# A change to a kernel

A Trainium2 kernel in raw Bass. Each change is traced through the code before it is run; then its result is given, and at the end why.

## The inputs

From the reference program:

~~~python
kernel_name = 'mk_early_fusion_embed_d1_tok_img1024_r4_1e73f5'
~~~

The reference program's inputs, by name, type and shape:

~~~text
x: float32 [8, 64, 256, 4]
x_txt: int32 [8, 128]
L0_tok_Wq_w: float32 [64, 64]
L0_tok_Wq_b: float32 [64]
L0_tok_Wk_w: float32 [64, 64]
L0_tok_Wk_b: float32 [64]
L0_tok_Wv_w: float32 [64, 64]
L0_tok_Wv_b: float32 [64]
L0_tok_w_bias: float32 [256, 256]
L0_tok_out_w: float32 [256, 256]
L0_tok_out_b: float32 [256]
L0_tok_ln_g: float32 [256]
L0_tok_ln_b: float32 [256]
L0_tok_local_mask: bool [256, 256]
L0_txt_emb: float32 [8000, 256]
L0_txt_Wq: float32 [4, 256, 256]
L0_txt_Wk: float32 [4, 256, 256]
L0_txt_Wv: float32 [4, 256, 256]
L0_txt_Wc: float32 [4, 256, 256]
L0_txt_W1: float32 [4, 256, 1024]
L0_txt_b1: float32 [4, 1024]
L0_txt_W2: float32 [4, 1024, 256]
L0_txt_b2: float32 [4, 256]
L0_txt_g1: float32 [4, 256]
L0_txt_be1: float32 [4, 256]
L0_txt_g2: float32 [4, 256]
L0_txt_be2: float32 [4, 256]
L0_attn_attention_mask: int32 [4, 1024]
L0_attn_Wq: float32 [256, 256]
L0_attn_bq: float32 [256]
L0_attn_Wqa: float32 [256, 256]
L0_attn_bqa: float32 [256]
L0_attn_Wk: float32 [256, 256]
L0_attn_bk: float32 [256]
L0_attn_Wka: float32 [256, 256]
L0_attn_bka: float32 [256]
L0_attn_Wv: float32 [256, 256]
L0_attn_bv: float32 [256]
L0_attn_gamma: float32 [256]
L0_attn_beta: float32 [256]
L0_ffn_w_g: float32 [256, 8]
L0_ffn_c_fc: float32 [8, 256, 1024]
L0_ffn_c_proj: float32 [8, 1024, 256]
~~~

## The kernel

This version passes the check below. Parts that the changes do not touch are left out, as marked.

~~~python
import concourse.bass as bass
from concourse import mybir
from contextlib import ExitStack
F32 = mybir.dt.float32
I32 = mybir.dt.int32
U32 = mybir.dt.uint32
U8 = mybir.dt.uint8
BF16 = mybir.dt.bfloat16
F32R = mybir.dt.float32r
ACT = mybir.ActivationFunctionType
ALU = mybir.AluOpType
AX = mybir.AxisListType
P = 128
B, F, L_TOK, HT = 8, 64, 256, 4
D = 256
DC = D // P
L_TXT = 128
VOCAB, H, KD, M, LAYERS = 8000, 16, 16, 1024, 4
MC = M // P
TPB = (L_TOK + L_TXT) // P
NT = B * TPB
E, TOPK = 8, 2
N = NT * P
# ... lines 24 to 26 left out
CT = 120
CTN = CAP // CT
HALF = CAP // 2
EPS = 1e-5
START = 64
# ... lines 32 to 49 left out
def program(nc, a, out):
    with ExitStack() as ctx:
        def sb(name, shape, dt=F32):
            return ctx.enter_context(nc.sbuf_tensor(name, shape, dt))
# ... lines 54 to 65 left out
        ps = ctx.enter_context(nc.psum_tensor("banks", [P, 8, 512], F32))
# ... lines 67 to 69 left out
        s["acc"] = nc.dram_tensor("mixed_rows", [N + P, D], F32, kind="Internal").ap()
# ... lines 71 to 134 left out
def load_text_layer(sp, s, lay, p):
# ... lines 136 to 138 left out
    for i, n in enumerate(("Wq", "Wk", "Wv")):
        sp.dma_start(w["qkv"][:, :, i, :], at(n)[bass.ds(lay, 1)].rearrange("o (c p) n -> p (o c) n", p=P)).then_inc(done, 16)
    sp.dma_start(w["wc"][:], at("Wc")[bass.ds(lay, 1)].rearrange("o (c p) n -> p (o c) n", p=P)).then_inc(done, 16)
    sp.dma_start(w["w1"][:], at("W1")[bass.ds(lay, 1)].rearrange("o (c p) n -> p (o c) n", p=P)).then_inc(done, 16)
    sp.dma_start(w["w2"][:], at("W2")[bass.ds(lay, 1)].rearrange("o (c p) n -> p (o c) n", p=P)).then_inc(done, 16)
    for i, n in enumerate(("b2", "g1", "be1", "g2", "be2")):
        sp.dma_start(w["vec"][:, i, :], at(n)[bass.ds(lay, 1), :].to_broadcast([P, D])).then_inc(done, 16)
    sp.dma_start(w["b1"][:], at("b1")[bass.ds(lay, 1), :].rearrange("o (c p) -> p (o c)", p=P), allow_slow_non_contiguous=True).then_inc(done, 16)
# ... lines 147 to 157 left out
def load_expert(sp, s, e):
    a, g, WS = s["a"], s["expert_phase"], s["expert_w"]["WS"]
    sp.dma_start(WS[:, 0, :].rearrange("p (c n) -> p c n", c=DC), a["L0_ffn_c_fc"][bass.ds(e, 1)].rearrange("o (c p) n -> p (o c) n", p=P)).then_inc(g["ew_loaded0"], 16)
    sp.dma_start(WS[:, 1, :].rearrange("p (c n) -> p c n", c=MC), a["L0_ffn_c_proj"][bass.ds(e, 1)].rearrange("o (c p) n -> p (o c) n", p=P)).then_inc(g["ew_loaded1"], 16)
def tok_phase(s, made):
# ... lines 163 to 169 left out
    nc, a, K, ident, Hs, ps, sb = s["nc"], s["a"], s["K"], s["ident"], s["Hs"], s["ps"], s["sb"]
    wraw = sb("tok_wraw", [F, 3, F])
    WT = sb("tok_wt", [F + 1, HT, 4 * F])
# ... lines 173 to 193 left out
    with blk:
        @blk.sync
        def _(sp):
# ... lines 197 to 202 left out
            for i, n in enumerate(("L0_tok_Wq_b", "L0_tok_Wk_b", "L0_tok_Wv_b")):
                sp.dma_start(WT[F:F + 1, :, i * F:(i + 1) * F], a[n].rearrange("(o h n) -> o h n", o=1, h=1).to_broadcast([1, HT, F])).then_inc(g["tb_load"], 16)
            sp.dma_start(WT[F:F + 1, :, 3 * F:], a["L0_tok_out_b"].rearrange("(o h n) -> o h n", o=1, n=F)).then_inc(g["tb_load"], 16)
# ... lines 206 to 215 left out
        def _(pool):
# ... lines 217 to 219 left out
            for b in range(B):
                pool.indirect_dma_start(out=Hs[:, b * TPB + 2, :], out_offset=None, in_=a["L0_txt_emb"],
                                        in_offset=bass.IndirectOffsetOnAxis(ap=ids[:, b:b + 1], axis=0)).then_inc(txt["sw_emb"], 16)
# ... lines 223 to 226 left out
        def _(pe):
            def project(t, lt):
# ... lines 229 to 232 left out
                for h in range(HT):
                    last = nc.tensor.matmul(ps[:, 2 * lt + h // 2, (h % 2) * 256:(h % 2) * 256 + 256],
                                            xv[:, h, lt * P:(lt + 1) * P], WT[:, h, :], start=True, stop=True)
# ... lines 236 to 248 left out
            def out_project(t, tt):
                pe.wait_ge(g["yt_done"], START + 2 * t + tt + 1)
                pe.wait_ge(g["tz_scaled"], START + 2 * t + tt)
                for c in range(DC):
                    last = nc.tensor.matmul(ps[:, 7, 0:D], YT[:, tt, c, :], ow[:, c, :], start=(c == 0), stop=(c == DC - 1))
                last.then_inc(g["o_done"], 1)
# ... lines 255 to 270 left out
            for t in range(B):
# ... lines 272 to 276 left out
                out_project(t, 0)
                if t + 1 < B:
                    mix(t + 1, 0)
                out_project(t, 1)
# ... lines 281 to 283 left out
        def _(act):
            def exps(t, lt):
                u = t % 2
                if lt == 0:
                    act.wait_ge(g["mix_done"], START + 2 * t - 2)
                    act.wait_ge(g["tz_scaled"], START + 2 * t - 2)
                act.wait_ge(g["proj_done"], START + 2 * t + lt + 1)
                v = ps[:, 2 * lt:2 * lt + 2, :].rearrange("p b (h f) -> p (b h) f", f=256)
                nc.scalar.activation(EK[:, u, lt, D:2 * D].rearrange("p (h f) -> p h f", f=F), v[:, :, F:2 * F], ACT.Exp)
                nc.scalar.activation(EQ[:, u, lt, :].rearrange("p (h f) -> p h f", f=F), v[:, :, 0:F], ACT.Exp, scale=-1.0)
                nc.scalar.activation(XR[:, u, lt, :].rearrange("p (h f) -> p h f", f=F), v[:, :, 3 * F:4 * F], ACT.Copy).then_inc(g["tokact_done"], 1)
# ... lines 295 to 302 left out
            for lt in range(2):
                exps(0, lt)
            for t in range(B):
                if t + 1 < B:
                    exps(t + 1, 0)
                    exps(t + 1, 1)
# ... lines 309 to 311 left out
        def _(dve):
            ch = Chain(dve, g["tok_chain"])
            ch.begin(0)
            def weigh(t, lt):
# ... lines 316 to 318 left out
                nc.vector.tensor_tensor(out=EK[:, u, lt, 0:D].rearrange("p (h f) -> p h f", f=F), in0=v[:, :, 2 * F:3 * F],
                                        in1=EK[:, u, lt, D:2 * D].rearrange("p (h f) -> p h f", f=F), op=ALU.mult).then_inc(g["ekv_done"], 1)
            def gate(t, tt):
                dve.wait_ge(g["mix_done"], START + 2 * t + tt + 1)
                dve.wait_ge(g["yt_tr"], START + 2 * t + tt - 1)
                ch.link(nc.vector.scalar_tensor_tensor(out=DEN[:, tt, :], in0=EQ[:, t % 2, tt, :], scalar=1.0, in1=ps[:, 4 + tt, D:2 * D], op0=ALU.add, op1=ALU.mult))
                ch.link(nc.vector.reciprocal(DEN[:, tt, :], DEN[:, tt, :]))
                nc.vector.tensor_tensor(out=Y[:, tt, :], in0=ps[:, 4 + tt, 0:D], in1=DEN[:, tt, :], op=ALU.mult).then_inc(g["y_done"], 1)
            def residual(t, tt):
                u = t % 2
                dve.wait_ge(g["o_done"], START + 2 * t + tt + 1)
                nc.vector.tensor_tensor(out=Z[:, u, tt, :], in0=ps[:, 7, 0:D], in1=XR[:, u, tt, :], op=ALU.add).then_inc(g["tz_scaled"], 1)
# ... lines 331 to 334 left out
                if tt == 1:
                    nc.vector.tensor_scalar(out=VE[:, u, :], in0=MV[:, u, :, 1], scalar1=EPS, scalar2=None, op0=ALU.add).then_inc(g["tvar_done"], 1)
            def norm(t, tt):
# ... lines 338 to 342 left out
                ch.link(nc.vector.tensor_scalar(out=z, in0=z, scalar1=MV[:, u, tt, 0:1], scalar2=RS[:, u, tt:tt + 1], op0=ALU.subtract, op1=ALU.mult))
                ch.link(nc.vector.tensor_tensor(out=z, in0=z, in1=gb[:, 0, :], op=ALU.mult))
                nc.vector.tensor_tensor(out=Hst(Hs, t * TPB + tt), in0=z, in1=gb[:, 1, :], op=ALU.add).then_inc(g["tok_out"], 1)
            dve.wait_ge(g["tm_load"], START + 32)
            nc.vector.tensor_tensor(out=wb[:], in0=wb[:], in1=msk[:].bitcast(U8), op=ALU.mult).then_inc(g["tw_mask"], 1)
            dve.wait_ge(s["consts_loaded"], 16)
            dve.wait_ge(g["tw_tr"], START + 1)
            for h in range(HT):
                nc.vector.tensor_copy(WT[0:F, h, 0:3 * F], ps[0:F, 0, 0:3 * F]).then_inc(g["tw_ready"], 1)
            nc.vector.tensor_copy(WT[0:F, :, 3 * F:], ident[0:F, None, 0:F].to_broadcast([F, HT, F])).then_inc(g["tw_ready"], 1)
# ... lines 353 to 359 left out
            ic.link(nc.vector.tensor_scalar(out=idn[:], in0=idf[:], scalar1=0.0, scalar2=float(VOCAB), op0=ALU.is_lt, op1=ALU.mult))
            ic.link(nc.vector.tensor_tensor(out=idf[:], in0=idf[:], in1=idn[:], op=ALU.add))
# ... lines 362 to 377 left out
def txt_phase(s, made):
    sem = s["sem"]
    if made is None:
        names = ["ids_loaded", "ids_chain", "ids_ready", "sw_emb", "emb_ready", "w_loaded0", "w_loaded1", "aids_ready", "ones_set",
                 "h_tr", "ht_done", "qk_mm", "q_done", "q2_done", "k_done", "k2_done", "v_mm", "v_done", "s_mm", "shift_done", "shift_tr", "shiftT_done", "strips_mm",
                 "st_mm", "exp_done", "pv_mm", "heads_read", "heads_done", "wc_mm", "z1_done", "var1_done", "rstd1_done", "h1_done", "h1b_done",
                 "h1_tr", "h1t_done", "ff1_mm", "ff1_done", "ff2_mm", "z2_done", "var2_done", "rstd2_done", "txt_out",
# ... lines 385 to 387 left out
    nc, a, K, ident, Hs, ps, sb = s["nc"], s["a"], s["K"], s["ident"], s["Hs"], s["ps"], s["sb"]
    G = 4
    NS = 8
    STEPS = 2 * LAYERS
# ... lines 392 to 409 left out
    H1B = sb("h1_b2", [P, 2, G, D])
    h1T = sb("h1T", [P, DC, G * P])
    F1T = sb("ff1T", [P, MC, G * P])
    ST = sb("txt_st", [P, 2, G, 6])
    MV = sb("txt_mv", [P, 2, G, 2])
# ... lines 415 to 421 stand in the diff
        return W[(t // 2) % 2]
    def weights_in(eng, t):
        if t % 2 == 0:
            lay = t // 2
            eng.wait_ge(g[f"w_loaded{lay % 2}"], START + 192 * (lay // 2) + 192)
    blk = nc.Block()
    with blk:
# ... lines 429 to 435 left out
        def _(pool):
# ... lines 437 to 441 left out
            def add_b2(t, j):
# ... lines 443 to 445 left out
                nc.gpsimd.tensor_tensor(out=H1B[:, t % 2, j, :], in0=Z[:, j, :], in1=w_of(t)["vec"][:, 0, :], op=ALU.add).then_inc(g["h1b_done"], 1)
            def rstd2(t, j):
                if t < 0:
                    return
                pool.wait_ge(g["var2_done"], START + G * t + j + 1)
# ... lines 451 to 465 stand in the diff
            for j in range(G):
                rstd2(STEPS - 1, j)
        @blk.tensor
        def _(pe):
            def h_columns(t, j):
# ... lines 471 to 478 left out
            def v_rows(t, j):
# ... lines 480 to 483 left out
                for c in range(DC):
                    last = nc.tensor.matmul(ps[:, BV[j % 2], 0:D], hT[:, c, j * P:(j + 1) * P], w_of(t)["qkv"][:, c, 2, :], start=(c == 0), stop=(c == DC - 1))
                last.then_inc(g["v_mm"], 1)
            def k_columns(t, dc):
                if dc == 0:
                    pe.wait_ge(g["v_done"], START + G * t + G)
                    pe.wait_ge(g["ht_done"], START + G * t + G)
                    if t > 0:
                        pe.wait_ge(g["exp_done"], START + 2 * NS * t)
                for c in range(DC):
                    last = nc.tensor.matmul(ps[:, BB + dc, :], w_of(t)["qkv"][:, c, 1, dc * P:(dc + 1) * P], hT[:, c, :], start=(c == 0), stop=(c == DC - 1))
                last.then_inc(g["qk_mm"], 1)
            def q_columns(t, dc):
                for c in range(DC):
                    last = nc.tensor.matmul(ps[:, BD[dc], :], w_of(t)["qkv"][:, c, 0, dc * P:(dc + 1) * P], hT[:, c, :], start=(c == 0), stop=(c == DC - 1))
                last.then_inc(g["qk_mm"], 1)
            def score(t, sl, i):
                j, c, r = sl // 2, sl % 2, 32 * i
                return nc.tensor.matmul(ps[:, BA + i % 2, (i // 2) * 256:(i // 2 + 1) * 256], QT[r:r + 32, c, j * P:(j + 1) * P],
# ... lines 503 to 525 left out
            def shift_columns(t, sl):
                pe.wait_ge(g["shift_done"], START + NS * t + sl + 1)
                nc.tensor.transpose(ps[:, BA, 0:P // 2].bitcast(BF16), NMP[:].rearrange("p b r -> p (b r)"), identB[:]).then_inc(g["shift_tr"], 1)
            def slot(t, sl):
                n = NS * t + sl
                pe.wait_ge(g["shiftT_done"], START + n + 1)
                if sl < 2:
                    pe.wait_ge(g["q2_done"], START + 2 * t + sl + 1)
                if sl == 0:
                    pe.wait_ge(g["k2_done"], START + 2 * t + 2)
                    pe.wait_ge(g["k_done"], START + 2 * t + 2)
                else:
                    pe.wait_ge(g["exp_done"], START + 2 * n)
                for i in (0, 1):
                    score_by_key(t, sl, i)
                if sl + 1 < NS:
                    scores_upper(t, sl + 1)
                for i in (0, 1):
                    last = shift(t, sl, i)
                last.then_inc(g["strips_mm"], 1)
                if sl > 0:
                    values(t, sl - 1)
                pe.wait_ge(g["strips_mm"], START + n + t + 2)
                if sl + 1 < NS:
                    scores_lower(t, sl + 1)
                for i in (2, 3):
                    score_by_key(t, sl, i)
                for i in (2, 3):
                    shift(t, sl, i).then_inc(g["st_mm"], 1)
# ... lines 555 to 566 left out
            def out_project(t, j):
                pe.wait_ge(g["heads_done"], START + G * t + j + 1)
                pe.wait_ge(g["h1t_done"], START + G * t + j)
                for c in range(DC):
                    last = nc.tensor.matmul(ps[:, BE, 0:D], OT[:, c, :], w_of(t)["wc"][:, c, :], start=(c == 0), stop=(c == DC - 1))
                last.then_inc(g["wc_mm"], 1)
            def h1_columns(t, j):
                pe.wait_ge(g["h1_done"], START + G * t + j + 1)
                for c in range(DC):
                    last = nc.tensor.transpose(ps[:, BE, D + c * P:D + (c + 1) * P], Z[:, j, c * P:(c + 1) * P], ident)
                last.then_inc(g["h1_tr"], 1)
            def up(t, m):
                if t < 0:
                    return
                if m < 2:
                    pe.wait_ge(g["q2_done"], START + 2 * (t + 1) + m + 1 if t + 1 < STEPS else START + 2 * STEPS)
                if m == 0:
                    pe.wait_ge(g["h1t_done"], START + G * t + G)
                if m >= 2:
                    pe.wait_ge(g["ff1_done"], START + MC * t + m - 1)
                for c in range(DC):
                    last = nc.tensor.matmul(ps[:, BD[m % 2], :], w_of(t)["w1"][:, c, m * P:(m + 1) * P], h1T[:, c, :], start=(c == 0), stop=(c == DC - 1))
                last.then_inc(g["ff1_mm"], 1)
# ... lines 590 to 597 stand in the diff
                    last = nc.tensor.matmul(ps[:, BD[j % 2], 0:D], F1T[:, m, j * P:(j + 1) * P], w_of(t)["w2"][:, m, :], start=(m == 0), stop=(m == MC - 1))
                if part == 1:
                    last.then_inc(g["ff2_mm"], 1)
            pe.wait_ge(g["emb_ready"], START + 1)
            pe.wait_ge(g["aids_ready"], START + 1 + DC)
# ... lines 603 to 607 left out
            k_columns(0, 0)
            q_columns(0, 0)
            k_columns(0, 1)
            scores_upper(0, 0)
            q_columns(0, 1)
# ... lines 613 to 674 stand in the diff
                    scores_lower(t + 1, 0)
                h1_columns(t, 3)
            for m in range(MC):
                up(STEPS - 1, m)
            for j in range(G):
                down(STEPS - 1, j, 0)
                down(STEPS - 1, j, 1)
        @blk.scalar
        def _(act):
# ... lines 684 to 686 left out
            def v_out(t, j):
                act.wait_ge(g["v_mm"], START + G * t + j + 1)
                nc.scalar.activation(VA[:, t % 2, j, :, 0:KD], ps[:, BV[j % 2], 0:D].rearrange("p (h k) -> p h k", k=KD), ACT.Copy).then_inc(g["v_done"], 1)
# ... lines 690 to 696 left out
            def shift_out(t, sl):
                act.wait_ge(g["shift_tr"], START + NS * t + sl + 1)
                for e in range(2):
                    last = nc.scalar.activation(NMT[:, sl % 2, e, :], ps[:, BA, 0:P // 2].bitcast(BF16), ACT.Copy, scale=K[:, C_ME + e:C_ME + e + 1])
                last.then_inc(g["shiftT_done"], 1)
            def exps(t, sl):
                n = NS * t + sl
                for x in range(2):
                    act.wait_ge(g["st_mm"], START + 2 * n + x + 1)
                    nc.scalar.activation(PR[:, n % 2, x, :], ps[:, BB + x, :], ACT.Exp).then_inc(g["exp_done"], 1)
            def h1_out(t, j):
                act.wait_ge(g["h1_tr"], START + G * t + j + 1)
                nc.scalar.activation(h1T[:, :, j * P:(j + 1) * P], ps[:, BE, D:2 * D].rearrange("p (c l) -> p c l", c=DC), ACT.Copy).then_inc(g["h1t_done"], 1)
            def relu(t, m):
                if t < 0:
                    return
                act.wait_ge(g["ff1_mm"], START + MC * t + m + 1)
                nc.scalar.activation(F1T[:, m, :], ps[:, BD[m % 2], :], ACT.Relu, bias=w_of(t)["b1"][:, m:m + 1]).then_inc(g["ff1_done"], 1)
# ... lines 715 to 718 left out
            for dc in range(DC):
                q_out(0, dc)
            for dc in range(DC):
                q_masked(0, dc)
            for t in range(STEPS):
# ... lines 724 to 744 stand in the diff
                shift_out(t, 5)
                h1_out(t, 0)
# ... lines 747 to 760 stand in the diff
                    v_out(t + 1, 2)
                    v_out(t + 1, 3)
                h1_out(t, 2)
                if more:
                    q_out(t + 1, 0)
                    q_masked(t + 1, 0)
                    q_out(t + 1, 1)
                h1_out(t, 3)
                if more:
                    q_masked(t + 1, 1)
            for m in range(MC):
                relu(STEPS - 1, m)
        @blk.vector
        def _(dve):
# ... lines 775 to 780 left out
            nc.vector.tensor_tensor(out=hv, in0=hv, in1=K[:, None, C_PE:C_PE + D].to_broadcast([P, B, D]), op=ALU.add).then_inc(g["emb_ready"], 1)
            ch = Chain(dve, g["txt_chain"])
            ch.begin(0)
            def k_out(t, dc):
                dve.wait_ge(g["qk_mm"], START + 4 * t + 2 * dc + 1)
                kt = ps[:, BB + dc, :].rearrange("p (g l) -> p g l", g=G)
                for e in range(2):
                    last = nc.vector.tensor_scalar(out=K2[:, dc, :, e, :], in0=kt, scalar1=K[:, C_EO + e:C_EO + e + 1], scalar2=None, op0=ALU.mult)
# ... lines 789 to 791 left out
            def row_max(t, sl):
                c = sl % 2
                dve.wait_ge(g["s_mm"], START + NS * t + sl + 1)
                ch.link(nc.vector.tensor_reduce(out=NM[:], in_=ps[:, BA:BA + 2, :].rearrange("p b (i l) -> p (b i) l", i=4), op=ALU.max, axis=AX.X, negate=True))
# ... lines 796 to 799 left out
            def heads_out(t, j):
                dve.wait_ge(g["pv_mm"], START + NS * t + 2 * j + 2)
                nc.vector.transpose(T1[:].rearrange("p a l -> p (a l)"), ps[:, BC, :]).then_inc(g["heads_read"], 1)
                dve.wait_ge(g["heads_read"], START + G * t + j + 1)
                ch.link(nc.vector.reciprocal(RC[:], T1[:, :, KD]))
                ch.link(nc.vector.tensor_tensor(out=T2[:], in0=T1[:, :, 0:KD], in1=RC[:, :, None].to_broadcast([P, 16, KD]), op=ALU.mult))
                dve.wait_ge(g["wc_mm"], START + G * t + j)
                nc.vector.transpose(OT[:].rearrange("p c l -> p (c l)"), T2[:].rearrange("p a k -> p (a k)")).then_inc(g["heads_done"], 1)
            def stats(z, i, j, t, count):
# ... lines 809 to 811 left out
                nc.vector.tensor_scalar(out=VE[:, i, j:j + 1], in0=MV[:, i, j, 1:2], scalar1=EPS, scalar2=None, op0=ALU.add).then_inc(g[count], 1)
            def norm(z, i, j, ga, be, to, count):
                ch.link(nc.vector.tensor_scalar(out=z, in0=z, scalar1=MV[:, i, j, 0:1], scalar2=RS[:, i, j:j + 1], op0=ALU.subtract, op1=ALU.mult))
                ch.link(nc.vector.tensor_tensor(out=z, in0=z, in1=ga, op=ALU.mult))
                nc.vector.tensor_tensor(out=to, in0=z, in1=be, op=ALU.add).then_inc(g[count], 1)
            def residual1(t, j):
# ... lines 818 to 820 left out
                nc.vector.tensor_tensor(out=Z[:, j, :], in0=ps[:, BE, 0:D], in1=Hst(Hs, tile_of(t, j)), op=ALU.add).then_inc(g["z1_done"], 1)
# ... lines 822 to 826 left out
            def residual2(t, j):
                if t < 0:
                    return
                dve.wait_ge(g["ff2_mm"], START + G * t + j + 1)
                dve.wait_ge(g["h1b_done"], START + G * t + j + 1)
                z = H1B[:, t % 2, j, :]
                nc.vector.tensor_tensor(out=z, in0=ps[:, BD[j % 2], 0:D], in1=z, op=ALU.add).then_inc(g["z2_done"], 1)
                dve.wait_ge(g["z2_done"], START + G * t + j + 1)
                stats(z, 1, j, t, "var2_done")
            def norm2(t, j):
                if t < 0:
                    return
                dve.wait_ge(g["rstd2_done"], START + G * t + j + 1)
                norm(H1B[:, t % 2, j, :], 1, j, w_of(t)["vec"][:, 3, :], w_of(t)["vec"][:, 4, :], Hst(Hs, tile_of(t, j)), "txt_out")
# ... lines 841 to 844 left out
            k_plain(0, 1)
            for t in range(STEPS):
                u = t - 1
                weights_in(dve, t)
                row_max(t, 1)
# ... lines 850 to 876 stand in the diff
                residual1(t, 3)
                if more:
                    k_plain(t + 1, 0)
                norm1(t, 3)
                if more:
# ... lines 882 to 884 left out
            for j in range(G):
                residual2(STEPS - 1, j)
                if j:
                    norm2(STEPS - 1, j - 1)
            norm2(STEPS - 1, G - 1)
GROUPS = ((0, 1), (2, 3), (4, 5), (6,), (7,))
ROW = D + 4
C_TOK, C_IDX, C_W0, C_W1 = D, D + 1, D + 2, D + 3
def mid_phase(s, made):
# ... lines 894 to 903 left out
    nc, a, K, ident, Hs, ps, sb = s["nc"], s["a"], s["K"], s["ident"], s["Hs"], s["ps"], s["sb"]
# ... lines 905 to 963 left out
    SI = sb("scatter_at", [P, NT, TOPK], I32)
# ... lines 965 to 982 left out
    with blk:
        @blk.sync
        def _(sp):
# ... lines 986 to 990 left out
            sp.dma_start(s["acc"][N:N + P, :], Z0[:, 0, 0:D]).then_inc(g["acc_filled"], 16)
            for n in range(NT):
                sp.wait_ge(g["attn_out"], START + n + 1)
                sp.dma_start(s["acc"][n * P:(n + 1) * P, :], Hs[:, n, :]).then_inc(g["acc_filled"], 16)
            sp.wait_ge(g["acc_filled"], START + 16 * (NT + 1))
        @blk.gpsimd
        def _(pool):
# ... lines 998 to 1003 left out
            def scatter(i, k, tiles):
# ... lines 1005 to 1008 left out
                for n in tiles:
                    pool.indirect_dma_start(out=s["xd"], out_offset=bass.IndirectOffsetOnAxis(ap=SI[:, n, k:k + 1], axis=0),
# ... lines 1011 to 1276 left out
        def _(dve):
# ... lines 1278 to 1281 left out
            def stats1(b):
# ... lines 1283 to 1292 left out
                nc.vector.tensor_scalar(out=VE[:, u, :], in0=MV[:, u, :, 1], scalar1=1.0 + EPS, scalar2=EPS * EPS, op0=ALU.mult, op1=ALU.add).then_inc(g["avar_done"], 1)
            def shift1(b):
                u = b % 2
                dve.wait_ge(g["arstd_done"], START + b + 1)
                nc.vector.scalar_tensor_tensor(out=SH[:, u, :], in0=MV[:, u, :, 0], scalar=-1.0, in1=RS[:, u, :], op0=ALU.mult, op1=ALU.mult).then_inc(g["shift1_done"], 1)
            def row_max1(n):
# ... lines 1299 to 1301 left out
                nc.vector.tensor_reduce(out=NM[:, 0, j:j + 1], in_=ps[:, B_QA[n % 2], D:2 * D], op=ALU.max, axis=AX.X, negate=True).then_inc(g["max1_done"], 1)
            def weigh_q(n):
# ... lines 1304 to 1308 left out
                nc.vector.scalar_tensor_tensor(out=WQ[:, j, :], in0=E1[:, j, :], scalar=RC[:, 0, j:j + 1], in1=ps[:, B_QA[n % 2], 0:D], op0=ALU.mult, op1=ALU.mult).then_inc(g["wq_done"], 1)
            def mix(n):
# ... lines 1311 to 1313 left out
                nc.vector.tensor_tensor(out=Mx[:, j, :], in0=ps[:, sum_bank(n, 0), 0:D], in1=KV[:, b % 2, j, 0:D], op=ALU.mult).then_inc(g["m_done"], 1)
            def row_max2(n):
                j = n % TPB
                dve.wait_ge(g["klog_mm"], START + n + 1)
                nc.vector.tensor_reduce(out=NM[:, 1, j:j + 1], in_=ps[:, sum_bank(n, 1), 0:D], op=ALU.max, axis=AX.X, negate=True).then_inc(g["max2_done"], 1)
            def weigh_k(n):
# ... lines 1320 to 1322 left out
                nc.vector.scalar_tensor_tensor(out=KW[:, j, :], in0=E2[:, j, :], scalar=RC[:, 1, j:j + 1], in1=Mx[:, j, :], op0=ALU.mult, op1=ALU.mult).then_inc(g["kw_done"], 1)
            def add_out(n):
                b, j = n // TPB, n % TPB
                dve.wait_ge(g["cum2_mm"], START + n + 1)
                nc.vector.tensor_tensor(out=TM[:, j, :], in0=ps[:, sum_bank(n, 2), 0:D], in1=KV[:, b % 2, j, D:2 * D], op=ALU.mult).then_inc(g["tm_done"], 1)
            def add_rows(n):
                dve.wait_ge(g["tm_done"], START + n + 1)
                nc.vector.tensor_tensor(out=Hst(Hs, n), in0=TM[:, n % TPB, :], in1=Hst(Hs, n), op=ALU.add).then_inc(g["attn_out"], 1)
            def stats3(b):
# ... lines 1332 to 1341 left out
                nc.vector.tensor_scalar(out=VE3[:], in0=MV3[:, :, 1], scalar1=EPS, scalar2=None, op0=ALU.add).then_inc(g["var3_done"], 1)
            def shift3(b):
                dve.wait_ge(g["rstd3_done"], START + b + 1)
                nc.vector.scalar_tensor_tensor(out=SH3[:], in0=MV3[:, :, 0], scalar=-1.0, in1=RS3[:], op0=ALU.mult, op1=ALU.mult).then_inc(g["shift3_done"], 1)
            def picks(i):
# ... lines 1347 to 1351 left out
                for k in range(TOPK):
                    top = TP[:, k, 0:nt]
                    index = X3[:, t0:t0 + nt, C_IDX] if k == 0 else ix
                    ch.link(nc.vector.tensor_reduce(out=top, in_=lg, op=ALU.max, axis=AX.X))
                    ch.link(nc.vector.tensor_tensor(out=eq, in0=lg, in1=top[:, :, None].to_broadcast([P, nt, E]), op=ALU.is_equal))
                    ch.link(nc.vector.tensor_tensor(out=eq, in0=eq, in1=rev, op=ALU.mult))
                    ch.link(nc.vector.tensor_reduce(out=index, in_=eq, op=ALU.max, axis=AX.X))
                    ch.link(nc.vector.tensor_tensor(out=oh[:, :, k, :], in0=rev, in1=index[:, :, None].to_broadcast([P, nt, E]), op=ALU.is_equal))
                    if k == 0:
                        ch.link(nc.vector.tensor_scalar(out=eq, in0=oh[:, :, 0, :], scalar1=-1.0, scalar2=1.0, op0=ALU.mult, op1=ALU.add))
                        ch.link(nc.vector.tensor_tensor(out=lg, in0=lg, in1=eq, op=ALU.mult))
                        ch.link(nc.vector.scalar_tensor_tensor(out=lg, in0=oh[:, :, 0, :], scalar=-3e38, in1=lg, op0=ALU.mult, op1=ALU.add))
# ... lines 1364 to 1366 left out
                for j in range(nt):
                    ch.link(nc.vector.tensor_tensor(out=CUM[:, j + 1, :, :].rearrange("p k e -> p (k e)"), in0=CUM[:, j, :, :].rearrange("p k e -> p (k e)"),
                                                    in1=oh[:, j, :, :].rearrange("p k e -> p (k e)"), op=ALU.add))
# ... lines 1370 to 1372 left out
            def weights(i):
                nt, t0 = TPB * len(GROUPS[i]), tiles_before(i)
                dve.wait_ge(g["gap_exp"], START + i + 1)
                ch.link(nc.vector.tensor_scalar(out=W1P[:, 0:nt], in0=GAP[:, 0:nt], scalar1=1.0, scalar2=None, op0=ALU.add))
                ch.link(nc.vector.reciprocal(X3[:, t0:t0 + nt, C_W0], W1P[:, 0:nt]))
                ch.link(nc.vector.tensor_tensor(out=X3[:, t0:t0 + nt, C_W1], in0=X3[:, t0:t0 + nt, C_W0], in1=GAP[:, 0:nt], op=ALU.mult))
            def slots(i):
# ... lines 1380 to 1388 left out
                nc.vector.tensor_tensor(out=at[:, :, 0, :], in0=inc[:, :, 0, :], in1=base[:, None, 0:E].to_broadcast([P, nt, E]), op=ALU.add)
                nc.vector.tensor_tensor(out=at[:, :, 1, :], in0=base[:, None, E:2 * E].to_broadcast([P, nt, E]), in1=inc[:, :, 1, :], op=ALU.subtract)
                ch.link(nc.vector.tensor_tensor(out=rk[:, :, 1, :], in0=inc[:, :, 1, :], in1=TOT[:, None, :].to_broadcast([P, nt, E]), op=ALU.add))
                nc.vector.sem_inc(g["ranks_read"], 1)
                flat = lambda x: x.rearrange("p t k e -> p (t k e)")
                ch.link(nc.vector.scalar_tensor_tensor(out=flat(ko), in0=flat(rk), scalar=float(CAP), in1=flat(OH[:, 0:nt, :, :]), op0=ALU.is_lt, op1=ALU.mult))
                ch.link(nc.vector.tensor_tensor(out=flat(at), in0=flat(at), in1=flat(ko), op=ALU.mult))
                nc.vector.tensor_reduce(out=kept, in_=ko, op=ALU.add, axis=AX.X)
                ch.link(nc.vector.tensor_reduce(out=sl, in_=at, op=ALU.add, axis=AX.X))
                trash = K[:, C_TRASH + TOPK * t0:C_TRASH + TOPK * (t0 + nt)].rearrange("p (t k) -> p t k", k=TOPK)
                ch.link(nc.vector.scalar_tensor_tensor(out=kept, in0=kept, scalar=-1.0, in1=trash, op0=ALU.add, op1=ALU.mult))
# ... lines 1400 to 1408 left out
            for c in range(DC):
                nc.vector.tensor_scalar(out=BQR[:, c, :], in0=ones, scalar1=COL[:, 2, c:c + 1], scalar2=None, op0=ALU.mult).then_inc(g["aw_rep"], 1)
# ... lines 1411 to 1413 left out
            nc.vector.tensor_scalar(out=W[:, :, 1, :], in0=ps[:, 1, :].rearrange("p (c n) -> p c n", n=D), scalar1=SCALE, scalar2=None, op0=ALU.mult).then_inc(g["aw_ready"], 1)
            dve.wait_ge(g["fold_mm"], START + 2)
            ch.link(nc.vector.tensor_tensor(out=BI[:, 1, :], in0=ps[:, 2, 0:D], in1=BI[:, 1, :], op=ALU.add))
            nc.vector.tensor_scalar(out=BI[:, 1, :], in0=BI[:, 1, :], scalar1=SCALE, scalar2=None, op0=ALU.mult).then_inc(g["aw_ready"], 1)
            nc.vector.tensor_scalar(out=WKA[:], in0=WKA[:], scalar1=SCALE, scalar2=None, op0=ALU.mult).then_inc(g["aw_ready"], 1)
            nc.vector.tensor_scalar(out=BKA[:], in0=BKA[:], scalar1=SCALE, scalar2=None, op0=ALU.mult).then_inc(g["aw_ready"], 1)
# ... lines 1420 to 1426 left out
            ch.link(nc.vector.tensor_scalar(out=ROWS[:], in0=BP[:, 0, :], scalar1=ident[0:3, 0:1], scalar2=None, op0=ALU.mult))
            ch.link(nc.vector.scalar_tensor_tensor(out=ROWS[:], in0=BP[:, 1, :], scalar=ident[0:3, 1:2], in1=ROWS[:], op0=ALU.mult, op1=ALU.add))
            nc.vector.scalar_tensor_tensor(out=ROWS[:], in0=BP[:, 2, :], scalar=ident[0:3, 2:3], in1=ROWS[:], op0=ALU.mult, op1=ALU.add).then_inc(g["bias_rows"], 1)
            shift1(1)
            dve.wait_ge(g["zeros_set"], START + 1)
            nc.vector.tensor_copy(Z0[:, :, C_TOK].bitcast(I32), K[:, C_SPARE:C_SPARE + 15]).then_inc(g["zeros_set"], 1)
            nc.vector.tensor_copy(X3[:, :, C_TOK].bitcast(I32), K[:, C_ROWID:C_ROWID + NT])
            nc.vector.memset(CUM[:, 0, :, :], 0.0)
            ch.link(nc.vector.tensor_scalar(out=REV[:], in0=K[:, C_IOTA:C_IOTA + E], scalar1=-1.0, scalar2=float(E), op0=ALU.mult, op1=ALU.add))
# ... lines 1436 to 1477 left out
def expert_phase(s, made):
    sem = s["sem"]
    if made is None:
        names = ["ew_loaded0", "ew_loaded1", "xe_loaded0", "xe_loaded1", "xe_tr", "xt_hi", "xt_done", "fc_mm", "w_split0", "w_split1",
                 "fc_hi", "fc_lo", "pj_hi", "pj_lo", "gelu_done", "g_hi", "g_split", "down_mm", "meta_eq", "meta_done", "ye_done", "sw_added0", "sw_added1", "out_stored"]
        return {n: sem(n) for n in names}
    g = made
    nc, a, K, ident, Hs, ps, sb = s["nc"], s["a"], s["K"], s["ident"], s["Hs"], s["ps"], s["sb"]
    TH = CTN // 2
    WS = s["expert_w"]["WS"]
    FC = [s["expert_w"]["FC"], [sb(f"w_fc_{x}1", [P, DC, M], F32R) for x in ("hi", "lo")]]
    PJ = [s["expert_w"]["PJ"], [sb(f"w_proj_{x}1", [P, MC, D], F32R) for x in ("hi", "lo")]]
    XE = s["shared"][0:CT, 0:2 * TH * ROW].rearrange("p (h t d) -> p h t d", h=2, t=TH)
    XT = [sb(f"x_expertT_{x}", [P, 2, DC, HALF], F32R) for x in ("hi", "lo")]
# ... lines 1492 to 1499 stand in the diff
    STEPS = 2 * E
    PIECES = 4
    PW = DC * M // PIECES
    def piece(n, i):
        if n % 2 == 1 and (n + 1) // 2 < E:
# ... lines 1505 to 1513 left out
    with blk:
        @blk.sync
        def _(sp):
            def rows_in(n):
                if n >= 2:
                    sp.wait_ge(g["xe_tr"], START + 2 * n - 2)
                    sp.wait_ge(g["meta_done"], START + n - 1)
                sp.dma_start(XE[:, n % 2, :, :], xd[n]).then_inc(g[f"xe_loaded{n % 2}"], 16)
            def weights_raw(x, which):
# ... lines 1523 to 1526 left out
                else:
                    sp.dma_start(WS[:, 1, :].rearrange("p (c n) -> p c n", c=MC), a["L0_ffn_c_proj"][x].rearrange("(c p) n -> p c n", p=P)).then_inc(g["ew_loaded1"], 16)
            for n in range(STEPS):
# ... lines 1530 to 1536 left out
            for h in range(2):
                sp.wait_ge(g[f"sw_added{h}"], 16 * E * TH)
            for i in range(2):
                sp.dma_start(out[i * (N // 4):(i + 1) * (N // 4), :], s["acc"][i * (N // 4):(i + 1) * (N // 4), :]).then_inc(g["out_stored"], 16)
            sp.wait_ge(g["out_stored"], START + 16 * 4)
        @blk.gpsimd
        def _(pool):
            for n in range(STEPS):
                for t in range(TH):
                    pool.wait_ge(g["ye_done"], START + n * TH + t + 1)
                    if t > 0:
# ... lines 1548 to 1554 stand in the diff
            def columns(n):
                h = n % 2
                pe.wait_ge(g[f"xe_loaded{h}"], START + 16 * (n // 2) + 16)
                pe.wait_ge(g["xt_done"], START + 2 * n)
                for c in range(DC):
                    for t in range(TH):
                        last = nc.tensor.transpose(ps[:, c, t * CT:(t + 1) * CT], XE[:, h, t, c * P:(c + 1) * P], ident[0:CT, 0:CT])
                    last.then_inc(g["xe_tr"], 1)
            def up(n):
                h, e = n % 2, n // 2
                if e == 0:
                    pe.wait_ge(g["w_split0"], START + 1)
                else:
                    pe.wait_ge(g["fc_lo"], START + PIECES * e)
                pe.wait_ge(g["xt_done"], START + 2 * n + 2)
                for m in range(MC):
                    pe.wait_ge(g["gelu_done"], START + n * MC + (m - 3))
                    for c in range(DC):
                        for x, y in PAIRS:
                            last = nc.tensor.matmul(ps[:, FCB[m % 4], 0:HALF], FC[e % 2][x][:, c, m * P:(m + 1) * P], XT[y][:, h, c, :],
                                                    start=((c, x, y) == (0, 0, 0)), stop=((c, x) == (DC - 1, 1)))
                    last.then_inc(g["fc_mm"], 1)
            def down(n):
                h, e = n % 2, n // 2
                if e == 0:
                    pe.wait_ge(g["w_split1"], START + 1)
                else:
                    pe.wait_ge(g["pj_lo"], START + PIECES * e)
                pe.wait_ge(g["g_split"], START + n * MC + MC)
                for t in range(TH):
                    pe.wait_ge(g["ye_done"], START + n * TH + (t - 1))
                    for m in range(MC):
                        for x, y in PAIRS:
                            last = nc.tensor.matmul(ps[0:CT, 5 + t % 2, 0:D], GH[x][:, h, m, t * CT:(t + 1) * CT], PJ[e % 2][y][:, m, :],
                                                    start=((m, x, y) == (0, 0, 0)), stop=((m, x) == (MC - 1, 1)))
                    last.then_inc(g["down_mm"], 1)
            columns(0)
            up(0)
            columns(1)
            for n in range(STEPS):
                if n + 1 < STEPS:
                    up(n + 1)
                if n + 2 < STEPS:
                    columns(n + 2)
                down(n)
        @blk.scalar
        def _(act):
            def weight_hi(n, i):
# ... lines 1603 to 1606 left out
                if i == 0:
                    act.wait_ge(g[f"ew_loaded{which}"], START + 16 * x + 16)
                    if which == 0:
                        act.wait_ge(g["fc_mm"], START + MC * (n - 1))
                    else:
                        act.wait_ge(g["down_mm"], START + TH * (n - 2))
                nc.scalar.activation(hi, raw, ACT.Copy).then_inc(g[("fc_hi", "pj_hi")[which]], 1)
            for n in range(STEPS):
                h = n % 2
                act.wait_ge(g["down_mm"], START + n * TH - TH)
                for m in range(MC):
                    act.wait_ge(g["fc_mm"], START + n * MC + m + 1)
                    act.wait_ge(g["g_split"], START + n * MC + m - 3)
                    nc.scalar.activation(G4[:, m % 4, :], ps[:, FCB[m % 4], 0:HALF], ACT.Gelu).then_inc(g["gelu_done"], 1)
                    act.wait_ge(g["gelu_done"], START + n * MC + m + 1)
# ... lines 1622 to 1625 left out
            for h in range(2):
                act.wait_ge(g[f"sw_added{h}"], 16 * E * TH)
            for i in range(2, 4):
                act.dma_start(out[i * (N // 4):(i + 1) * (N // 4), :], s["acc"][i * (N // 4):(i + 1) * (N // 4), :]).then_inc(g["out_stored"], 16)
        @blk.vector
        def _(dve):
            def rows_out(n):
                h = n % 2
                if n >= 2:
# ... lines 1635 to 1650 stand in the diff
                for c in range(DC):
                    dve.wait_ge(g["xe_tr"], START + 2 * n + (c + 1))
                    nc.vector.tensor_copy(XT[0][:, h, c, :], ps[:, c, 0:HALF]).then_inc(g["xt_hi"], 1)
                for c in range(DC):
                    dve.wait_ge(g["xt_hi"], START + 2 * n + (c + 1))
                    nc.vector.tensor_tensor(out=XT[1][:, h, c, :], in0=ps[:, c, 0:HALF], in1=XT[0][:, h, c, :].bitcast(F32), op=ALU.subtract).then_inc(g["xt_done"], 1)
# ... lines 1657 to 1663 left out
            def split_gelu(n):
                dve.wait_ge(g["down_mm"], START + n * TH - TH)
                for m in range(MC):
                    dve.wait_ge(g["g_hi"], START + n * MC + m + 1)
# ... lines 1668 to 1671 left out
            meta(0)
            split_gelu(0)
            columns_out(1)
            meta(1)
            for n in range(STEPS):
                if n + 1 < STEPS:
# ... lines 1678 to 1686 stand in the diff
    i = np.arange(P)
    k[:, C_ID:C_ID + P] = np.eye(P)
    k[:, C_TRI:C_TRI + P] = i[:, None] <= i[None, :]
    k[:, C_STRI:C_STRI + P] = i[:, None] < i[None, :]
    k[:, C_ONE:C_ONE + P] = 1.0
# ... lines 1692 to 1732 left out
~~~

## The check

Each version is built for the chip and then run in the instruction-level simulator with its race detector on. The run must end, and the outputs must be finite and agree with the reference within bounds. A version can fail by a data race, a semaphore race, a deadlock, NaN or inf, wrong values, a read of memory that it has not written, or a refusal by the build. The simulator fills memory that was never written with NaN and refuses most reads of bytes that still belong to an earlier tile.

## Change 1, to the kernel above

~~~diff
--- before.py
+++ after.py
@@ -415,7 +415,7 @@
     VE = sb("txt_ve", [P, 2, G])
     RS = sb("txt_rs", [P, 2, G])
     BA, BB, BC, BE, BD = 0, 2, 4, 5, (6, 7)
-    BV = (BA, BA + 1)
+    BV = (BA + 1, BA)
     def tile_of(t, j):
         return (t % 2) * (G * TPB) + j * TPB + 2
     def w_of(t):
@@ -451,15 +451,15 @@
                 nc.gpsimd.tensor_tensor(out=RS[:, 1, j:j + 1], in0=VE[:, 1, j:j + 1], in1=K[:, C_NHALF:C_NHALF + 1], op=ALU.pow).then_inc(g["rstd2_done"], 1)
             for t in range(STEPS):
                 weights_in(pool, t)
+                rstd2(t - 1, 0)
                 rstd1(t, 0)
+                rstd2(t - 1, 1)
                 add_b2(t, 0)
-                rstd2(t - 1, 0)
+                rstd2(t - 1, 2)
                 rstd1(t, 1)
+                rstd2(t - 1, 3)
                 add_b2(t, 1)
-                rstd2(t - 1, 1)
-                rstd2(t - 1, 2)
                 rstd1(t, 2)
-                rstd2(t - 1, 3)
                 add_b2(t, 2)
                 rstd1(t, 3)
                 add_b2(t, 3)
@@ -590,8 +590,8 @@
             def down(t, j, part):
                 if t < 0:
                     return
+                pe.wait_ge(g["ff1_done"], START + MC * t + 4 * part + 4)
                 if part == 0:
-                    pe.wait_ge(g["ff1_done"], START + MC * t + MC)
                     if j >= 2:
                         pe.wait_ge(g["z2_done"], START + G * t + j - 1)
                 for m in range(4 * part, 4 * part + 4):
@@ -613,62 +613,63 @@
             scores_lower(0, 0)
             for t in range(STEPS):
                 u = t - 1
+                more = t + 1 < STEPS
                 up(u, 0)
                 shift_columns(t, 0)
                 up(u, 1)
                 slot(t, 0)
                 up(u, 2)
+                up(u, 3)
                 shift_columns(t, 1)
-                up(u, 3)
+                up(u, 4)
                 slot(t, 1)
-                up(u, 4)
+                up(u, 5)
+                up(u, 6)
                 shift_columns(t, 2)
-                up(u, 5)
+                up(u, 7)
                 slot(t, 2)
-                up(u, 6)
+                down(u, 0, 0)
                 shift_columns(t, 3)
-                up(u, 7)
+                down(u, 0, 1)
                 slot(t, 3)
                 out_project(t, 0)
-                down(u, 0, 0)
+                down(u, 1, 0)
                 shift_columns(t, 4)
-                down(u, 0, 1)
+                down(u, 1, 1)
                 slot(t, 4)
-                down(u, 1, 0)
+                down(u, 2, 0)
                 shift_columns(t, 5)
                 h1_columns(t, 0)
-                down(u, 1, 1)
+                down(u, 2, 1)
                 slot(t, 5)
                 out_project(t, 1)
-                down(u, 2, 0)
+                down(u, 3, 0)
                 shift_columns(t, 6)
-                down(u, 2, 1)
+                down(u, 3, 1)
                 slot(t, 6)
-                down(u, 3, 0)
-                down(u, 3, 1)
-                more = t + 1 < STEPS
-                shift_columns(t, 7)
-                h1_columns(t, 1)
-                slot(t, 7)
                 if more:
                     h_columns(t + 1, 0)
                     h_columns(t + 1, 1)
+                shift_columns(t, 7)
+                h1_columns(t, 1)
+                if more:
                     v_rows(t + 1, 0)
-                out_project(t, 2)
+                slot(t, 7)
                 if more:
                     h_columns(t + 1, 2)
                     v_rows(t + 1, 1)
+                out_project(t, 2)
                 values(t, 7)
                 if more:
                     h_columns(t + 1, 3)
                     v_rows(t + 1, 2)
                     v_rows(t + 1, 3)
+                    k_columns(t + 1, 0)
                 h1_columns(t, 2)
                 if more:
-                    k_columns(t + 1, 0)
+                    q_columns(t + 1, 0)
                 out_project(t, 3)
                 if more:
-                    q_columns(t + 1, 0)
                     k_columns(t + 1, 1)
                     scores_upper(t + 1, 0)
                     q_columns(t + 1, 1)
@@ -724,21 +725,22 @@
                 u = t - 1
                 if u >= 0:
                     weights_in(act, u)
+                more = t + 1 < STEPS
                 relu(u, 0)
                 shift_out(t, 0)
                 relu(u, 1)
                 exps(t, 0)
                 relu(u, 2)
+                relu(u, 3)
                 shift_out(t, 1)
-                relu(u, 3)
+                relu(u, 4)
                 exps(t, 1)
-                relu(u, 4)
+                relu(u, 5)
+                relu(u, 6)
                 shift_out(t, 2)
-                relu(u, 5)
+                relu(u, 7)
                 exps(t, 2)
-                relu(u, 6)
                 shift_out(t, 3)
-                relu(u, 7)
                 exps(t, 3)
                 shift_out(t, 4)
                 exps(t, 4)
@@ -747,14 +749,15 @@
                 exps(t, 5)
                 shift_out(t, 6)
                 exps(t, 6)
-                more = t + 1 < STEPS
-                shift_out(t, 7)
-                h1_out(t, 1)
-                exps(t, 7)
                 if more:
                     h_out(t + 1, 0)
                     h_out(t + 1, 1)
+                shift_out(t, 7)
+                h1_out(t, 1)
+                if more:
                     v_out(t + 1, 0)
+                exps(t, 7)
+                if more:
                     h_out(t + 1, 2)
                     v_out(t + 1, 1)
                     h_out(t + 1, 3)
@@ -850,27 +853,27 @@
                 row_max(t, 2)
                 row_max(t, 3)
                 heads_out(t, 0)
+                residual2(u, 0)
                 row_max(t, 4)
                 residual1(t, 0)
+                residual2(u, 1)
                 norm1(t, 0)
                 row_max(t, 5)
                 heads_out(t, 1)
-                residual2(u, 0)
+                norm2(u, 0)
+                residual2(u, 2)
                 row_max(t, 6)
                 residual1(t, 1)
-                residual2(u, 1)
+                norm2(u, 1)
+                residual2(u, 3)
                 norm1(t, 1)
-                norm2(u, 0)
                 row_max(t, 7)
-                residual2(u, 2)
-                residual2(u, 3)
+                norm2(u, 2)
+                norm2(u, 3)
                 heads_out(t, 2)
-                norm2(u, 1)
                 residual1(t, 2)
-                norm2(u, 2)
+                heads_out(t, 3)
                 norm1(t, 2)
-                norm2(u, 3)
-                heads_out(t, 3)
                 more = t + 1 < STEPS
                 if more:
                     k_out(t + 1, 0)
@@ -1492,8 +1495,9 @@
     G4 = sb("gelu_raw", [P, 4, HALF])
     GH = [sb(f"gelu_{x}", [P, 2, MC, HALF], F32R) for x in ("hi", "lo")]
     YO = s["shared"][0:CT, 2 * TH * ROW:2 * TH * (ROW + D)].rearrange("p (h t d) -> p h t d", h=2, t=TH)
-    TI = sb("token_of", [CT, 4, TH], I32)
-    WT = sb("weight_of", [CT, 4, 3, TH])
+    RING = 8
+    TI = sb("token_of", [CT, RING, TH], I32)
+    WT = sb("weight_of", [CT, RING, 3, TH])
     PAIRS = ((0, 0), (0, 1), (1, 0))
     xd = s["xd"][0:SLOTS, :].rearrange("(s t p) d -> s p t d", t=TH, p=CT)
     FCB = (2, 3, 4, 7)
@@ -1548,7 +1552,7 @@
                         pool.wait_ge(g[f"sw_added{n % 2}"], 16 * (TH * (n // 2) + t))
                     elif n > 0:
                         pool.wait_ge(g[f"sw_added{1 - n % 2}"], 16 * TH * ((n + 1) // 2))
-                    pool.indirect_dma_start(out=s["acc"], out_offset=bass.IndirectOffsetOnAxis(ap=TI[:, n % 4, t:t + 1], axis=0),
+                    pool.indirect_dma_start(out=s["acc"], out_offset=bass.IndirectOffsetOnAxis(ap=TI[:, n % RING, t:t + 1], axis=0),
                                             in_=YO[:, n % 2, t, :], in_offset=None, compute_op=ALU.add).then_inc(g[f"sw_added{n % 2}"], 16)
         @blk.tensor
         def _(pe):
@@ -1635,16 +1639,16 @@
                     dve.wait_ge(g[f"sw_added{h}"], 16 * TH * (n // 2))
                 for t in range(TH):
                     dve.wait_ge(g["down_mm"], START + n * TH + t + 1)
-                    nc.vector.tensor_scalar(out=YO[:, h, t, :], in0=ps[0:CT, 5 + t % 2, 0:D], scalar1=WT[:, n % 4, 2, t:t + 1], scalar2=None, op0=ALU.mult).then_inc(g["ye_done"], 1)
+                    nc.vector.tensor_scalar(out=YO[:, h, t, :], in0=ps[0:CT, 5 + t % 2, 0:D], scalar1=WT[:, n % RING, 2, t:t + 1], scalar2=None, op0=ALU.mult).then_inc(g["ye_done"], 1)
             def meta(n):
                 h, e = n % 2, n // 2
                 col = XE[:, h, :, :]
                 index = float(E - e)
-                nc.vector.scalar_tensor_tensor(out=WT[:, n % 4, 0, :], in0=col[:, :, C_IDX], scalar=index, in1=col[:, :, C_W0], op0=ALU.is_equal, op1=ALU.mult)
-                nc.vector.scalar_tensor_tensor(out=WT[:, n % 4, 1, :], in0=col[:, :, C_IDX], scalar=index, in1=col[:, :, C_W1], op0=ALU.not_equal, op1=ALU.mult)
-                nc.vector.tensor_copy(TI[:, n % 4, :], col[:, :, C_TOK].bitcast(I32)).then_inc(g["meta_eq"], 1)
+                nc.vector.scalar_tensor_tensor(out=WT[:, n % RING, 0, :], in0=col[:, :, C_IDX], scalar=index, in1=col[:, :, C_W0], op0=ALU.is_equal, op1=ALU.mult)
+                nc.vector.scalar_tensor_tensor(out=WT[:, n % RING, 1, :], in0=col[:, :, C_IDX], scalar=index, in1=col[:, :, C_W1], op0=ALU.not_equal, op1=ALU.mult)
+                nc.vector.tensor_copy(TI[:, n % RING, :], col[:, :, C_TOK].bitcast(I32)).then_inc(g["meta_eq"], 1)
                 dve.wait_ge(g["meta_eq"], START + n + 1)
-                nc.vector.tensor_tensor(out=WT[:, n % 4, 2, :], in0=WT[:, n % 4, 0, :], in1=WT[:, n % 4, 1, :], op=ALU.add).then_inc(g["meta_done"], 1)
+                nc.vector.tensor_tensor(out=WT[:, n % RING, 2, :], in0=WT[:, n % RING, 0, :], in1=WT[:, n % RING, 1, :], op=ALU.add).then_inc(g["meta_done"], 1)
             def columns_out(n):
                 h = n % 2
                 dve.wait_ge(g["fc_mm"], START + n * MC - MC)
@@ -1678,9 +1682,8 @@
                     split_gelu(n + 1)
                 if n + 2 < STEPS:
                     columns_out(n + 2)
+                    meta(n + 2)
                 rows_out(n)
-                if n + 2 < STEPS:
-                    meta(n + 2)
 def _constants():
     import numpy as np
     k = np.zeros((P, C_ALL), np.float32)
~~~

### Trace

1. Hunks in order.
 - `BV` swaps: v_rows(0) and (2) use bank 1, (1) and (3) use bank 0.
 - Pool loop: rstd2 calls move earlier (`var2_done`, `rstd2_done`).
 - `down`: the `ff1_done` wait becomes `START + MC * t + 4 * part + 4` for both parts (F1T, banks 6 and 7).
 - PE loop: up, down, h_columns, v_rows, k_columns and q_columns move earlier.
 - ACT loop: relu, h_out and v_out move to match.
 - DVE loop: residual2, norm2 and heads_out move earlier.
 - Expert phase: TI and WT rings go from 4 to `RING = 8`, and meta(n+2) now precedes rows_out(n).

2. BV swap with v_rows(t+1,0) before slot(t,7). It writes bank 1. row_max reads `ps[:, BA:BA + 2, :]`, so banks 0 and 1. Is row_max(t,7) finished? PE has passed shift_columns(t,7), which waits `shift_done` at START+8t+8, and that increment follows row_max 7 on the DVE. shift_columns itself fills bank 0, read by shift_out(t,7). v_rows(t+1,1) in bank 0 comes after slot(t,7), which waits `shiftT_done` at START+8t+8. Both banks are free when written. The inner waits of v_rows are left out.

3. Pool order against DVE order, for a middle t. DVE: residual2(u,0), row_max 4, residual1(t,0), residual2(u,1), norm1(t,0), row_max 5, heads_out(t,1), norm2(u,0), residual2(u,2), row_max 6, residual1(t,1), norm2(u,1), residual2(u,3), norm1(t,1). Pool: rstd2(0), rstd1(0), rstd2(1), add_b2(0), rstd2(2), rstd1(1), rstd2(3). norm1(t,1) needs rstd1(1), which stands behind rstd2(2), fed by residual2(u,2), earlier on the DVE. norm1(t,0) needs rstd1(0), behind rstd2(0), fed by residual2(u,0). No cycle. At t=0 u is -1 and these return.

4. PE against DVE. residual2(u,0) needs down(u,0,1), issued after shift_columns(t,3); that needs row_max 3, earlier on the DVE. residual2(u,1) needs down(u,1,1), before slot 4; its shift_columns(t,4) needs row_max 4, which precedes residual2(u,1). down(u,2,0) waits `z2_done` for residual2(u,0), already behind row_max 4. down(u,3,0) waits for residual2(u,1), ahead of row_max 5. residual2(u,3) needs down(u,3,1), which follows shift_columns(t,6), and row_max 6 precedes it. These waits can all be met.

5. PE against ACT in the loop. PE: up0, shift0, up1, slot0, up2, up3, shift1, up4, slot1, up5, up6, shift2, up7, slot2. ACT: relu0, shift0, relu1, exps0, relu2, relu3, shift1, relu4, exps1, relu5, relu6, shift2, relu7, exps2. up(m) needs relu(m-2): up6 needs relu4, reachable after up4; up7 needs relu5, after exps1, after slot1. No cycle.

6. The weakened wait in `down`. up(m) writes bank `BD[m % 2]` and relu(m) reads it; down(t,0,*) writes bank 6. F1T is covered: part 0 reads m 0 to 3 after four relus, part 1 reads 4 to 7 after eight. But the old wait for all MC relus also guarded bank 6 against relu(6). Does something else guard it now?
 In the loop, down(u,0,0) follows slot(t,2), which waits `shiftT_done` START+8t+3. shift_out(t,2) stands after relu(u,6) on ACT. The Trainium skill's PSUM page calls the ScalarE queue strict FIFO, so that increment, at the completion of a later ACT instruction, covers relu(u,6). Bank 6 is safe there. Bank 7 is written by down(u,1,0), after down(u,0,1) has waited for all eight relus.

7. The same question for the tail: `for m in range(MC): up(STEPS - 1, m)` followed by `down(STEPS - 1, j, 0)`. Here t=7, MC=8.
 - up(7,6) writes bank 6 and increments `ff1_mm` to START+63.
 - relu(7,6) waits for START+63, then reads all of `ps[:, 6, :]` and increments `ff1_done` to START+63.
 - up(7,7) waits `ff1_done` at START+56+6 = START+62, so only relus 0 to 5 are finished.
 - down(7,0,0) waits `ff1_done` at START+56+4 = START+60, already passed by up(7,7)'s wait. j=0 skips `z2_done`.
 - Its first matmul, m=0 with `start=True`, writes `ps[:, BD[0], 0:D]`, bank 6, columns 0 to 255.
 No slot or shift_columns stands between; the only intervening PE instructions are up(7,7)'s two matmuls. relu(7,6) reads the same columns of the same bank, with nothing ordering it before that write. The `down` hunk prints the whole head of the function, so there is no hidden wait there.
 Before the change, the first down waited START+64, after relu(7,7). The only remaining wait for relu(7,6) is in down(7,0,1), at START+64, after part 0 has already written.

8. Is it only theoretical? By the skill's figures, two N=512 matmuls warm take about 430 ns, while a 512-column activation with a pointer bias takes about 280+427 ns. relu(7,6) starts when up(7,6) completes, so it would still be reading when down(7,0,0) writes. Either way there is no happens-before. The skill's PSUM page also names a TensorE write beside a ScalarE read on one bank and quadrant as a collision.

9. Remaining PE moves. k_columns(t+1,0) before h1_columns(t,2) waits `v_done` for all four v_outs and `exp_done` 16(t+1); ACT has exps(t,7) and v_out(t+1,3) ahead of h1_out(t,2). q_columns(t+1,0) writes bank 6 after h1_columns(t,2), whose `h1_done` comes from norm1(t,2), behind residual2(u,2) on the DVE, so residual2(u,2) has read the bank. heads_out(t,3) before norm1(t,2) needs values(t,7) and `wc_mm` of out_project(t,2), both earlier on PE than h1_columns(t,2). The bank and waits of h_columns are left out.

10. Expert ring. All TI and WT uses now index `n % RING`; slot n+2 differs from slot n, and reuse lies eight steps apart. meta(n+2) reads XE half h after columns_out(n+2), which waits `xe_tr` of step n+2, after PE saw `xe_loaded`. rows_in waits `meta_done` START+n-1, met earlier than before. The growth is a few hundred bytes at most for small TH.

11. Weighing. Deadlock candidates close on the printed order. The fault is the tail of the text phase: down(7,0,0) overwrites bank 6 unordered with relu(7,6)'s read. It is an ordering gap present on every schedule and a race detector should report it; wrong values would only follow. The forecast is a data race on PSUM bank 6.

Verdict before the run: it fails with a data race (chance of passing: 5 in 100).

### Result

The version failed with a data race.

~~~text
PsumBankConflict: PSUM bank conflict (core 0): Activation READ(banks) and the earlier PE WRITE(banks) both use PSUM bank 6, partitions 0-31, and nothing orders them: the earlier instruction is PE instruction #2187 and engine Activation is only synchronized with PE instructions through #2181.
Prior Instruction I-4383 :  PE Matmult out=[dt.float32@banks_set+3072:[[4096, 128], [1, 256]]] in=[dt.float32@w_21_set+768:[[2048, 128], [1, 256]], dt.float32@ff1T_set+1536:[[4096, 128], [1, 128]]] start_tensor_calc=False stop_tensor_calc=False tile_size=(128, 128) tile_position=(0, 0) 
Current Instruction I-5256 : ACT Activation wait:S[ff1_mm]>=127 out=[dt.float32@ff1T_set+3072:[[4096, 128], [1, 512]]] in=[dt.float32@banks_set+3072:[[4096, 128], [1, 512]], dt.float32@w_b11_set+6:[[8, 128], [1, 1]], 1, 0] func=ActivationFunctionType.Relu  update:S[ff1_done]++1
~~~

## Trying a fix

Step 7 found it: `ff1_mm` 127 is START + 63, `relu(7, 6)`; PE #2187 is the fourth matmul of `down(7, 0, 0)`, and offset 3072 is bank 6. A repair must put relu 6 before part 0; waiting for seven relus suffices, while part 1 keeps eight.

~~~diff
--- before.py
+++ after.py
@@ -591,5 +591,5 @@
                 if t < 0:
                     return
-                pe.wait_ge(g["ff1_done"], START + MC * t + 4 * part + 4)
+                pe.wait_ge(g["ff1_done"], START + MC * t + MC - 1 + part)
                 if part == 0:
                     if j >= 2:
~~~

Part 0 now waits START + 63 in the tail, so relu 6 has left bank 6; part 1 waits START + 64, and only then is bank 7 written. In the loop `slot(t, 2)` already stands behind relu 6, so no new cycle arises. `up` issues all eight pieces first, so the count can be reached. The remaining risk is a hidden fault in the expert ring, where `meta(n + 2)` moved; eight slots appear to cover it. Chance of passing: 88 in 100.

The patched version passed the check.

The pass confirms that `START + MC * t + MC - 1 + part` closes the race in the simulator; the patched version was not run on a chip. No run tested the ring hunk alone. It cures the fault and gives up only part 0's overlap with relu 6 in the tail, which was the race itself: `up(7, 7)` already waited for relus 0 to 5, and part 0 may still overlap relu 7. In the forecast "only then is bank 7 written" is false: `up(7, 7)` writes it after START + 62; `down` writes it later.

## Why change 1 failed

The rule comes from the Trainium skill's PSUM page: accesses of two engines to one bank and quadrant must be ordered. That page has a TensorE write beside a ScalarE read raise `PSUM_COLLISION` and return wrong data, so a chip would be harmed whenever the two overlap (not run). Before the change, the wait for all MC relus, which covered the F1T pieces that `down` reads, also kept `down` off the bank.

The trace in hindsight. The forecast of a data race was right, and step 7 decided it.

Step 4 is false in "already behind row_max 4": on the DVE residual2(u,0) stands before row_max(t,4); its conclusion holds.

Step 7 is false in "The only remaining wait for relu(7,6) is in down(7,0,1)": part 1 of j = 1 to 3 also waits for START+64; down(7,0,1) is the first.

Step 8's "about 430 ns" is a guess: it uses bf16 timings, while `h1T`, which `up` reads, is declared with the default `dt=F32`. Its "relu(7,6) starts when up(7,6) completes" is also not exact: relu(7,6) stands behind relu(7,5) in the ScalarE queue as well. Step 2's order of `shift_done` after row_max rests on left-out lines, and step 10's growth on an unprinted CAP, from which TH comes.

The patched version's pass shows that the reordered loops, the BV swap and the ring together raise no further report in the simulator; it tests none of them alone.

To carry over. When a wait on a consumer's count is lowered to what the data needs, check which PSUM bank that count was also freeing, and check it again in the tail after the loop, where the in-loop instructions that gave the order are absent.
